# A change to a kernel

A Trainium2 kernel in Tile for eight cores. Each change is traced through the code before it is run; then its result is given, and at the end why.

## The inputs

From the reference program:

~~~python
kernel_name = 'mk_adaln_d1_jaxref_r4_d3448b'
~~~

The reference program's inputs, by name, type and shape, before any split over the cores:

~~~text
L0_attn_x: bfloat16 [2, 4096, 256]
L0_attn_f_in_proj: bfloat16 [1024, 256]
L0_attn_f_conv_w: bfloat16 [512, 1, 4]
L0_attn_f_conv_b: bfloat16 [512]
L0_attn_f_x_proj: bfloat16 [96, 512]
L0_attn_f_dt_w: bfloat16 [512, 64]
L0_attn_f_dt_b: bfloat16 [512]
L0_attn_f_A_log: bfloat16 [512, 16]
L0_attn_f_D: bfloat16 [512]
L0_attn_f_out_proj: bfloat16 [256, 512]
L0_attn_b_in_proj: bfloat16 [1024, 256]
L0_attn_b_conv_w: bfloat16 [512, 1, 4]
L0_attn_b_conv_b: bfloat16 [512]
L0_attn_b_x_proj: bfloat16 [96, 512]
L0_attn_b_dt_w: bfloat16 [512, 64]
L0_attn_b_dt_b: bfloat16 [512]
L0_attn_b_A_log: bfloat16 [512, 16]
L0_attn_b_D: bfloat16 [512]
L0_attn_b_out_proj: bfloat16 [256, 512]
L0_attn_ln_g: bfloat16 [256]
L0_attn_ln_b: bfloat16 [256]
L0_ffn_w1_w: bfloat16 [1024, 256]
L0_ffn_w1_s: bfloat16 [1024]
L0_ffn_w2_w: bfloat16 [1024, 256]
L0_ffn_w2_s: bfloat16 [1024]
L0_ffn_h1_w: bfloat16 [1024, 1024]
L0_ffn_h1_s: bfloat16 [1024]
L0_ffn_h2_w: bfloat16 [1024, 1024]
L0_ffn_h2_s: bfloat16 [1024]
L0_ffn_w3_w: bfloat16 [256, 1024]
L0_ffn_w3_s: bfloat16 [256]
L0_c: bfloat16 [2, 256]
L0_wmod: bfloat16 [256, 1536]
~~~

## The kernel

This version passes the check below.

~~~python
from concourse import mybir
import concourse.bass as bass
from concourse.kernels.custom_comms.mesh import tile_mesh_allgather_device, tile_mesh_alltoall_device
F = mybir.dt.float32
BF = mybir.dt.bfloat16
ACT = mybir.ActivationFunctionType
ALU = mybir.AluOpType
ALLC = ("core_a", "core_b", "hbm")
GROUPS = [list(range(8))]
EPS = 1e-5
NCH = 8
T = 512
def input_shard_spec():
    s = {
        "L0_attn_x": ("core_a", None, None),
        "L0_c": ("core_a", None),
        "L0_ffn_w3_w": (None, ALLC),
    }
    for n in ("w1", "w2", "h1", "h2"):
        s[f"L0_ffn_{n}_w"] = (ALLC, None)
        s[f"L0_ffn_{n}_s"] = (ALLC,)
    return s
def kernel(tc, ins, outs):
    nc = tc.nc
    V, S, G, SP = nc.vector, nc.scalar, nc.gpsimd, nc.sync
    class Counted:
        cols = 0.0
        def matmul(self, out, lhsT, rhs, **k):
            n = 1
            for d in rhs.shape[1:]:
                n *= d
            self.cols += n * rhs.shape[0] / 128
            return nc.tensor.matmul(out, lhsT, rhs, **k)
    PE = Counted()
    ins = {k: v[(slice(None),) * len(v.shape)] for k, v in ins.items()}
    out = outs[0]
    x_in = ins["L0_attn_x"][0].rearrange("(n p) m -> n p m", p=128)
    pid_sp = SP.partition_id()
    dir_sp = (pid_sp // 2) % 2
    half_sp = pid_sp % 2
    k_sp = pid_sp % 4
    pid_v = V.partition_id()
    dir_v = (pid_v // 2) % 2
    pid_a = S.partition_id()
    dir_a = (pid_a // 2) % 2
    base_a = (pid_a // 4) * 4
    from contextlib import ExitStack
    es = ExitStack()
    with es:
        pool = lambda name, bufs, **k: es.enter_context(tc.tile_pool(name=name, bufs=bufs, **k))
        cst = pool("cst", 1)
        dram = pool("dram", 1, space=bass.MemoryType.DRAM)
        dramr = pool("dramr", 2, space=bass.MemoryType.DRAM)
        w1 = pool("w1", 1)
        w2 = pool("w2", 2)
        w3 = pool("w3", 3)
        w4 = pool("w4", 4)
        wa = pool("wa", 4)
        psd = pool("psd", 2, space=bass.MemoryType.PSUM)
        psy = pool("psy", 1, space=bass.MemoryType.PSUM)
        psg = pool("psg", 3, space=bass.MemoryType.PSUM)
        def gbank(name="pg"):
            return psg.tile([128, 512], F, name=name, tag="pg")
        xin = {}
        def load_x(c):
            xt = w2.tile([128, 4, 256], BF, name="xt")
            for k in range(4):
                ti = 4 * c + k
                SP.dma_start(out=xt[:, k, :], in_=x_in[bass.ds(dir_sp * (31 - 2 * ti) + ti, 1)].rearrange("n p m -> (n p) m"))
            xin[c] = xt
        cT = cst.tile([128, 2], BF, name="cT")
        wmod = cst.tile([128, 2, 1536], BF, name="wmod")
        stg = cst.tile([128, 8, 22 * 128], BF, name="stg", tag="wall")
        sf = stg[:].rearrange("p a b -> p (a b)")
        s_ip = sf[:, 0:4096].rearrange("p (k m) -> p k m", m=256)
        s_op = sf[:, 4096:6144].rearrange("p (d h b c) -> p d h b c", d=2, h=2, b=2)
        s_xp = sf[:, 6144:7168].rearrange("p (k c) -> p k c", c=128)
        s_dw = sf[:, 7168:7680].rearrange("p (k r) -> p k r", r=64)
        s_al = sf[:, 7680:7808].rearrange("p (k r) -> p k r", r=16)
        s_cw = sf[:, 7808:7840].rearrange("p (k r) -> p k r", r=4)
        s_cb = sf[:, 7840:7848].rearrange("p (k r) -> p k r", r=1)
        s_db = sf[:, 7848:7856].rearrange("p (k r) -> p k r", r=1)
        s_D = sf[:, 7856:7864].rearrange("p (k r) -> p k r", r=1)
        W = lambda n, i: ins[f"L0_attn_{'fb'[i]}_{n}"]
        SP.dma_start(out=cT[:], in_=ins["L0_c"].rearrange("o (b p) -> p (o b)", p=128))
        for i in range(2):
            S.dma_start(out=s_ip[:, 8 * i:8 * i + 4, :], in_=W("in_proj", i)[0:512, :].rearrange("(h p) m -> p h m", p=128))
        wmod_in = ins["L0_wmod"].rearrange("(b p) e -> p b e", p=128)
        SP.dma_start(out=wmod[:, :, 0:512], in_=wmod_in[:, :, 0:512])
        for i in range(2):
            S.dma_start(out=s_cw[:, 4 * i:4 * i + 4, :], in_=W("conv_w", i).rearrange("(h p) o k -> p h (o k)", p=128))
        load_x(0)
        for i in range(2):
            S.dma_start(out=s_xp[0:96, 4 * i:4 * i + 4, :], in_=W("x_proj", i).rearrange("r (h c) -> r h c", c=128))
            SP.dma_start(out=s_ip[:, 8 * i + 4:8 * i + 8, :], in_=W("in_proj", i)[512:1024, :].rearrange("(h p) m -> p h m", p=128))
        for i in range(2):
            S.dma_start(out=s_cb[:, 4 * i:4 * i + 4, :], in_=W("conv_b", i).rearrange("(h p o) -> p h o", p=128, o=1))
            SP.dma_start(out=s_dw[:, 4 * i:4 * i + 4, :], in_=W("dt_w", i).rearrange("(h p) r -> p h r", p=128))
        for i in range(2):
            S.dma_start(out=s_db[:, 4 * i:4 * i + 4, :], in_=W("dt_b", i).rearrange("(h p o) -> p h o", p=128, o=1))
            SP.dma_start(out=s_al[:, 4 * i:4 * i + 4, :], in_=W("A_log", i).rearrange("(h p) r -> p h r", p=128))
            SP.dma_start(out=s_D[:, 4 * i:4 * i + 4, :], in_=W("D", i).rearrange("(h p o) -> p h o", p=128, o=1))
        load_x(1)
        SP.dma_start(out=wmod[:, :, 512:1536], in_=wmod_in[:, :, 512:1536])
        for i in range(2):
            for b in range(2):
                SP.dma_start(out=s_op[:, i, :, b, :], in_=W("out_proj", i)[128 * b:128 * b + 128, :].rearrange("p (h c) -> p h c", c=256))
        I = cst.tile([128, 128], BF, name="I")
        IJ = cst.tile([128, 2, 128], BF, name="IJ")
        P = cst.tile([128, 128], BF, name="P")
        mask = cst.tile([128, 32], BF, name="mask")
        G.memset(IJ[:], 1.0)
        G.affine_select(out=IJ[:, 0, :], in_=IJ[:, 0, :], compare_op=ALU.is_equal, fill=0.0, base=0, pattern=[[-1, 128]], channel_multiplier=1)
        G.affine_select(out=IJ[:, 1, :], in_=IJ[:, 1, :], compare_op=ALU.is_equal, fill=0.0, base=-127, pattern=[[1, 128]], channel_multiplier=1)
        V.tensor_copy(I[:], IJ[:, 0, :])
        V.tensor_copy(P[:], IJ[:, bass.ds(dir_v, 1), :].rearrange("p a b -> p (a b)"))
        J = IJ[:, 1, :]
        V.tensor_reduce(out=mask[:], in_=IJ[:, 0, :].rearrange("p (q j) -> p j q", q=4), op=ALU.max, axis=mybir.AxisListType.X)
        half_v = pid_v % 2
        ipx = w3.tile([128, 4, 256], BF, name="ipx", tag="h")
        ipz = w3.tile([128, 2, 256], BF, name="ipz", tag="hc")
        xp = w3.tile([96, 4, 128], BF, name="xp", tag="hc")
        dw = cst.tile([128, 2, 64], BF, name="dw")
        al = cst.tile([128, 2, 16], BF, name="al")
        opw = w3.tile([128, 512], BF, name="opw", tag="hc")
        o4 = dir_v * 4 + half_v * 2
        r4 = dir_v * 4 + 2 - half_v * 2
        o8 = dir_v * 8 + half_v * 2
        r8 = dir_v * 8 + 2 - half_v * 2
        own4 = bass.ds(o4, 2)
        oth4 = bass.ds(r4, 2)
        nh = cst.tile([128, 4], F, name="nh")
        G.memset(nh[:], -0.5)
        xns = {}
        def rstd(var_ap, n, eps, name):
            ve = w2.tile([128, 4], F, name="ve_" + name)
            V.tensor_scalar_add(ve[:, 0:n], var_ap, eps)
            rs = w2.tile([128, 4], F, name="rs_" + name)
            G.tensor_tensor(rs[:, 0:n], ve[:, 0:n], nh[:, 0:n], ALU.pow)
            return rs
        def norm(c):
            xt = xin.pop(c)
            st = w2.tile([128, 4, 6], F, name="st")
            mv = w2.tile([128, 4, 2], F, name="mv")
            for k in range(4):
                V.bn_stats(st[:, k, :], xt[:, k, :])
                if k == 1:
                    yield
            for k in range(4):
                V.bn_aggr(mv[:, k, :], st[:, k, :])
            rs = rstd(mv[:, :, 1], 4, EPS, "p")
            yield
            nm = w2.tile([128, 4], F, name="nm")
            if c >= 2:
                V.scalar_tensor_tensor(nm[:], mv[:, :, 0], -1.0, rs[:], ALU.mult, ALU.mult)
            xn = xns[c] = w1.tile([128, 4, 256], BF, name="xn")
            for k in range(4):
                if c < 2:
                    V.tensor_scalar(xn[:, k, :], xt[:, k, :], mv[:, k, 0:1], rs[:, k:k + 1], ALU.subtract, ALU.mult)
                else:
                    S.activation(xn[:, k, :], xt[:, k, :], ACT.Identity, bias=nm[:, k:k + 1], scale=rs[:, k:k + 1])
            if c + 2 < NCH:
                load_x(c + 2)
            yield
        for _ in norm(0):
            pass
        csf = cst.tile([128, 2], F, name="csf")
        S.activation(csf[:], cT[:], ACT.Silu)
        csp = cst.tile([128, 3, 2], BF, name="csp")
        r1 = cst.tile([128, 2], F, name="r1")
        r2 = cst.tile([128, 2], F, name="r2")
        V.tensor_copy(csp[:, 0], csf[:])
        V.tensor_sub(r1[:], csf[:], csp[:, 0])
        V.tensor_copy(csp[:, 1], r1[:])
        V.tensor_sub(r2[:], r1[:], csp[:, 1])
        V.tensor_copy(csp[:, 2], r2[:])
        modp = cst.tile([128, 4, 2], F, name="modp")
        def mods(i0):
            pm = gbank()
            for i in (i0, i0 + 1):
                v = (1, 0, 4, 3)[i]
                for mb in range(2):
                    n = 0
                    for part in range(3):
                        for kb in range(2):
                            PE.matmul(pm[:, i * 2 + mb:i * 2 + mb + 1], wmod[:, kb, v * 256 + mb * 128:v * 256 + mb * 128 + 128], csp[:, part, kb:kb + 1], start=(n == 0), stop=(n == 5))
                            n += 1
            V.tensor_copy(modp[:, i0:i0 + 2, :].rearrange("p a b -> p (a b)"), pm[:, 2 * i0:2 * i0 + 4])
            V.tensor_scalar_add(modp[:, i0:i0 + 1, :], modp[:, i0:i0 + 1, :], 1.0)
        mods(0)
        CA, SA, CB, SB = (lambda mb, i=i: modp[:, i, mb:mb + 1] for i in range(4))
        cwf = cst.tile([128, 16], F, name="cwf")
        cw3 = cwf[:].rearrange("p (k r) -> p k r", r=4)
        V.tensor_copy(cw3[:, 0:2], s_cw[:, own4, :])
        V.tensor_copy(cw3[:, 2:4], s_cw[:, oth4, :])
        V.tensor_copy(ipx[:, 0:2], s_ip[:, bass.ds(o8, 2), :])
        V.tensor_copy(ipx[:, 2:4], s_ip[:, bass.ds(r8, 2), :])
        dg = wa.tile([128, 16, 128], BF, name="dg", tag="a")
        for i in range(16):
            (V if i % 4 else G).tensor_scalar_mul(dg[:, i, :], I[:], cwf[:, i:i + 1])
        cbf = cst.tile([128, 4], F, name="cbf")
        V.tensor_copy(cbf[:, 0:2].unsqueeze(2), s_cb[:, own4, :])
        V.tensor_copy(cbf[:, 2:4].unsqueeze(2), s_cb[:, oth4, :])
        Wt = cst.tile([128, 4, 2, 512], BF, name="Wt")
        for tap in range(4):
            for mb in range(2):
                pw = gbank()
                for g in range(4):
                    PE.matmul(pw[:, g * 128:(g + 1) * 128], ipx[:, g, mb * 128:(mb + 1) * 128], dg[:, g * 4 + tap, :], start=True, stop=True)
                if mb == 0:
                    V.tensor_copy(Wt[:, tap, mb, :], pw[:])
                else:
                    S.copy(Wt[:, tap, mb, :], pw[:])
        dbDf = cst.tile([128, 2, 2], F, name="dbDf")
        Wz = cst.tile([128, 2, 256], BF, name="Wz")
        xpA = cst.tile([128, 4, 96], BF, name="xpA")
        dwT = cst.tile([64, 2, 128], BF, name="dwT")
        opT = cst.tile([128, 2, 256], BF, name="opT")
        Aneg = cst.tile([128, 32], F, name="Aneg")
        dD = cst.tile([128, 2, 128], BF, name="dD")
        def prep_rest():
            V.tensor_copy(xp[:, 0:2], s_xp[0:96, own4, :])
            V.tensor_copy(xp[:, 2:4], s_xp[0:96, oth4, :])
            V.tensor_copy(ipz[:], s_ip[:, bass.ds(o8 + 4, 2), :])
            V.tensor_copy(dw[:], s_dw[:, own4, :])
            V.tensor_copy(dbDf[:, 0, :].unsqueeze(2), s_db[:, own4, :])
            V.tensor_copy(dbDf[:, 1, :].unsqueeze(2), s_D[:, own4, :])
            V.tensor_copy(al[:], s_al[:, own4, :])
            V.tensor_copy(opw[:].unsqueeze(1), s_op.rearrange("p d h b c -> p (d h) (b c)")[:, bass.ds(dir_v * 2 + half_v, 1), :])
            pw = gbank()
            for mb in range(2):
                for g in range(2):
                    PE.matmul(pw[:, mb * 256 + g * 128:mb * 256 + (g + 1) * 128], ipz[:, g, mb * 128:(mb + 1) * 128], I[:], start=True, stop=True)
            V.tensor_copy(Wz[:].rearrange("p a b -> p (a b)"), pw[:])
            pw = gbank()
            pw4 = pw[:, 0:384].rearrange("p (g c) -> p g c", g=4)
            for g in range(4):
                PE.matmul(pw4[:, g, :], xp[:, g, :], I[0:96, 0:96], start=True, stop=True)
            V.tensor_copy(xpA[:], pw4)
            pw = gbank()
            for g in range(2):
                PE.matmul(pw[0:64, g * 128:(g + 1) * 128], dw[:, g, :], I[:], start=True, stop=True)
            V.tensor_copy(dwT[:].rearrange("p a b -> p (a b)"), pw[0:64, 0:256])
            pw = gbank()
            for g in range(2):
                for mb in range(2):
                    PE.matmul(pw[:, g * 256 + mb * 128:g * 256 + (mb + 1) * 128], opw[:, mb * 256 + g * 128:mb * 256 + (g + 1) * 128], I[:], start=True, stop=True)
            V.tensor_copy(opT[:].rearrange("p a b -> p (a b)"), pw[:])
            for g in range(2):
                V.tensor_scalar_mul(dD[:, g, :], I[:], dbDf[:, 1, g:g + 1])
        halo = cst.tile([128, 2, 3], BF, name="halo")
        G.memset(halo[:], 0.0)
        hl = cst.tile([128, 2, 16], F, name="hl")
        V.memset(hl[:], 0.0)
        send = cst.tile([128, 8, 256], BF, name="send")
        G.memset(send[:], 0.0)
        wown = cst.tile([128, 22 * 128], BF, name="wown", tag="ev")
        wall = cst.tile([128, 8, 22 * 128], BF, name="wall")
        modb = cst.tile([128, 4, 256], F, name="modb")
        def prep_ffn():
            wn = {}
            for n, cols in (("w1", 256), ("w2", 256), ("h1", 1024), ("h2", 1024)):
                t = (w2 if cols == 1024 else w1).tile([128, cols], BF, name=f"nat_{n}", tag={"w1": "xn2_0", "w2": "xn2_1"}.get(n, "hA"))
                SP.dma_start(out=t[:], in_=ins[f"L0_ffn_{n}_w"])
                s1 = cst.tile([128, 1], BF, name=f"s_{n}")
                SP.dma_start(out=s1[:], in_=ins[f"L0_ffn_{n}_s"].rearrange("(p o) -> p o", o=1))
                s1f = cst.tile([128, 1], F, name=f"sf_{n}")
                V.tensor_copy(s1f[:], s1[:])
                d = cst.tile([128, 128], BF, name=f"d_{n}")
                V.tensor_scalar_mul(d[:], I[:], s1f[:])
                wn[n] = (t, d)
            t3 = cst.tile([128, 2, 128], BF, name="nat_w3")
            SP.dma_start(out=t3[:], in_=ins["L0_ffn_w3_w"].rearrange("(b p) k -> p b k", p=128))
            s3 = cst.tile([128, 2], BF, name="s_w3")
            SP.dma_start(out=s3[:], in_=ins["L0_ffn_w3_s"].rearrange("(b p) -> p b", p=128))
            s3f = cst.tile([128, 2], F, name="sf_w3")
            V.tensor_copy(s3f[:], s3[:])
            d3 = cst.tile([128, 2, 128], BF, name="d_w3")
            for b in range(2):
                V.tensor_scalar_mul(d3[:, b, :], I[:], s3f[:, b:b + 1])
            blocks = []
            for n, nb in (("w1", 2), ("w2", 2), ("h1", 8), ("h2", 8)):
                t, d = wn[n]
                blocks += [(t[:, k * 128:(k + 1) * 128], d[:]) for k in range(nb)]
            blocks += [(t3[:, b, :], d3[:, b, :]) for b in range(2)]
            yield
            for i0 in range(0, 22, 4):
                bl = blocks[i0:i0 + 4]
                pw = gbank()
                for i, (l, r) in enumerate(bl):
                    PE.matmul(pw[:, i * 128:(i + 1) * 128], l, r, start=True, stop=True)
                yield
                S.copy(wown[:, i0 * 128:(i0 + len(bl)) * 128], pw[:, 0:len(bl) * 128])
            mods(2)
            yield
            tile_mesh_allgather_device(tc, wall[:], wown[:], "R P F -> S P R F", replica_groups=GROUPS, stream="w")
            yield
            csb = cst.tile([128, 3, 2, 128], BF, name="csb", tag="recv4")
            V.tensor_copy(csb[:], csp[:].unsqueeze(3).broadcast_to([128, 3, 2, 128]))
            lnt = w2.tile([128, 2, 256], BF, name="lnt", tag="th")
            for i, n in enumerate(("ln_g", "ln_b")):
                SP.dma_start(out=lnt[:, i, :], in_=ins[f"L0_attn_{n}"].rearrange("(o m) -> o m", o=1).broadcast_to([128, 256]))
            def bc(v):
                pw = gbank()
                n = 0
                for part in range(3):
                    for kb in range(2):
                        PE.matmul(pw[:, 0:256], csb[:, part, kb, :], wmod[:, kb, v * 256:(v + 1) * 256], start=(n == 0), stop=(n == 5))
                        n += 1
                return pw
            def gate(pw, dst):
                sg = w1.tile([128, 256], F, name="sg", tag="t2")
                ab = w2.tile([128, 256], F, name="ab", tag="x1_0")
                V.tensor_scalar(sg[:], pw[:, 0:256], 0.0, 2.0, ALU.is_ge, ALU.mult)
                V.tensor_scalar_add(sg[:], sg[:], -1.0)
                V.tensor_mul(ab[:], sg[:], pw[:, 0:256])
                V.scalar_tensor_tensor(dst, ab[:], 0.25, sg[:], ALU.max, ALU.mult)
            ga = w1.tile([128, 256], F, name="ga", tag="d2")
            pw = bc(2)
            yield
            gate(pw, ga[:])
            pw = bc(5)
            yield
            gate(pw, modb[:, 3, :])
            yield
            V.tensor_mul(modb[:, 0, :], ga[:], lnt[:, 0, :])
            pw = bc(1)
            yield
            V.scalar_tensor_tensor(modb[:, 1, :], pw[:, 0:256], 1.0, ga[:], ALU.add, ALU.mult)
            pw = bc(0)
            yield
            V.tensor_add(modb[:, 2, :], pw[:, 0:256], lnt[:, 1, :])
            V.tensor_mul(modb[:, 2, :], modb[:, 2, :], ga[:])
            yield
            for r in range(8):
                G.tensor_mul(wall[:, r, 20 * 128:22 * 128], wall[:, r, 20 * 128:22 * 128], modb[:, 3, :])
                yield
        ch = {}
        def prologue(c):
            d = ch[c] = {}
            xn = xns.pop(c)
            hT = w1.tile([128, 2, 3 + T], BF, name="hT")
            S.copy(hT[:, :, 0:3], halo[:])
            pts = []
            for mb in range(2):
                pt = gbank()
                pts.append(pt)
                for k in range(4):
                    PE.matmul(pt[:, k * 128:(k + 1) * 128], xn[:, k, mb * 128:(mb + 1) * 128], P[:], start=True, stop=True)
            yield
            for mb in range(2):
                S.activation(hT[:, mb, 3:], pts[mb][:], ACT.Identity, bias=SA(mb), scale=CA(mb))
            xz = w2.tile([128, 6, T], BF, name="xz")
            xi, zs = d["xi"], d["zs"] = xz[:, 0:4, :], xz[:, 4:6, :]
            for g in range(4):
                pt = gbank()
                for tap in range(4):
                    for mb in range(2):
                        PE.matmul(pt[:], Wt[:, tap, mb, g * 128:(g + 1) * 128], hT[:, mb, tap:tap + T], start=(tap == 0 and mb == 0), stop=(tap == 3 and mb == 1), skip_group_check=True)
                    if tap == 1:
                        yield
                if g == 0:
                    S.copy(halo[:], hT[:, :, T:T + 3])
                yield
                S.activation(xz[:, g, :], pt[:], ACT.Silu if c == 0 else ACT.Identity, bias=cbf[:, g:g + 1])
            pts = []
            for g in range(2):
                pt = gbank()
                pts.append(pt)
                for mb in range(2):
                    PE.matmul(pt[:], Wz[:, mb, g * 128:(g + 1) * 128], hT[:, mb, 3:3 + T], start=(mb == 0), stop=(mb == 1))
            yield
            if c == 0:
                for g in range(2):
                    S.activation(xz[:, 4 + g, :], pts[g][:], ACT.Silu)
            else:
                for g in range(2):
                    S.copy(xz[:, 4 + g, :], pts[g][:])
                xzf = xz[:].rearrange("p a b -> p (a b)")
                S.activation(xzf, xzf, ACT.Silu)
            yield
            pt = gbank()
            for g in range(4):
                PE.matmul(pt[0:96, :], xpA[:, g, :], xi[:, g, :], start=(g == 0), stop=(g == 3))
            yield
            dcs = w1.tile([96, T], BF, name="dcs")
            S.copy(dcs[:], pt[0:96, :])
            dc = d["dc"] = dramr.tile([16, T], BF, name="dcd")
            SP.dma_start(out=dc[:], in_=dcs[80:96, :])
            pts = []
            for g in range(2):
                pt = gbank()
                pts.append(pt)
                PE.matmul(pt[:], dwT[:, g, :], dcs[0:64, :], start=True, stop=True)
            yield
            dt = d["dt"] = w2.tile([128, 2, T], BF, name="dt")
            for g in range(2):
                S.activation(dt[:, g, :], pts[g][:], ACT.Softplus, bias=dbDf[:, 0, g:g + 1])
            pt2 = gbank()
            pb = pt2[:, 0:128].rearrange("p (b s) -> p b s", s=16)
            for b in range(8):
                for par in range(2):
                    PE.matmul(pb[64 * par:64 * par + 64, b, :], dcs[64:80, b::8], I[64:80, 64:80], start=True, stop=True)
            yield
            BT = w2.tile([128, 8, 8], BF, name="BT")
            pv = pt2[:, 0:128].rearrange("p (b pp r s) -> p b pp r s", b=8, pp=4, r=2)
            for par in range(2):
                (V.tensor_copy if c == 0 else S.copy)(BT[64 * par:64 * par + 64].rearrange("p b (pp s) -> p b pp s", pp=4), pv[64 * par:64 * par + 64, :, :, par, :])
            dgB = d["dgB"] = w2.tile([128, 8, 32, 8], BF, name="dgB")
            half_dgB = lambda E, b0: E.tensor_mul(dgB[:, b0:b0 + 4], mask[:].unsqueeze(1).unsqueeze(3).broadcast_to([128, 4, 32, 8]), BT[:, b0:b0 + 4].unsqueeze(2).broadcast_to([128, 4, 32, 8]))
            half_dgB(G, 0)
            u = w1.tile([128, 2, T], BF, name="u")
            for g in range(2):
                V.tensor_mul(u[:, g, :], dt[:, g, :], xi[:, g, :])
            uT = d["uT"] = w2.tile([128, 2, 8, 128], BF, name="uT")
            for g in range(2):
                pts = []
                for b0 in range(0, 8, 4):
                    pt = gbank()
                    pts.append(pt)
                    for b in range(4):
                        for par in range(2):
                            PE.matmul(pt[64 * par:64 * par + 64, b * 128:(b + 1) * 128], u[:, g, b0 + b::8], I[:], start=True, stop=True)
                if g == 0:
                    half_dgB(V if c == 0 else G, 4)
                yield
                for i, b0 in enumerate((0, 4)):
                    E = V.tensor_copy if c == 0 and g == 0 else S.copy
                    E(uT[:, g, b0:b0 + 4, :].rearrange("p a b -> p (a b)"), pts[i][:])
            yield
        recv = {}
        NP = 16 * NCH
        A_, PD_, H_, HC_, CQ_, YAC_ = {}, {}, {}, {}, {}, {}
        def idx(n):
            return n // 16, n % 8, (n // 8) % 2
        def e_cq(n):
            c, p, g = idx(n)
            t = CQ_[n] = w4.tile([128, 2, T], BF, name="Cq")
            SP.dma_start(out=t[:], in_=ch[c]["dc"][2 * p:2 * p + 2, :].unsqueeze(0).broadcast_to([128, 2, T]))
        def e_exp(n):
            c, p, g = idx(n)
            a = A_[n] = wa.tile([128, 2, T], F, name="a")
            for s in range(2):
                i = g * 16 + 2 * p + s
                S.activation(a[:, s, :], ch[c]["dt"][:, g, :], ACT.Exp, scale=Aneg[:, i:i + 1])
        def e_pd(n, warm=0):
            c, p, g = idx(n)
            par, pp = p % 2, p // 2
            uT, dgB = ch[c]["uT"], ch[c]["dgB"]
            pd = PD_[n] = psd.tile([128, T, 2], F, name="pd")
            for _ in range(warm):
                PE.matmul(pd[:, 0:256, :], I[:], Wt[:, 0, 0, :], start=True, stop=True, skip_group_check=True)
            for b in range(8):
                for q in range(2):
                    r = 64 * par + 32 * q
                    PE.matmul(pd[:, q * 256 + b:(q + 1) * 256:8, :], uT[r:r + 32, g, b, :], dgB[r:r + 32, b, :, 2 * pp:2 * pp + 2], start=True, stop=True, skip_group_check=True)
        def e_scan(n):
            c, p, g = idx(n)
            h = H_[n] = w3.tile([128, 2, T], BF, name="h")
            a, pd = A_.pop(n), PD_.pop(n)
            for s in range(2):
                V.tensor_tensor_scan(h[:, s, :], a[:, s, :], pd[:, :, s], hl[:, g, 2 * p + s:2 * p + s + 1], ALU.mult, ALU.add)
        def e_hc(n):
            c, p, g = idx(n)
            h = H_.pop(n)
            hc = HC_[n] = w3.tile([128, 2, T], BF, name="hc")
            G.tensor_mul(hc[:], h[:], CQ_.pop(n)[:])
            if c + 1 < NCH:
                G.tensor_copy(hl[:, g, 2 * p:2 * p + 2], h[:, :, T - 1])
        def e_yac(n):
            c, p, g = idx(n)
            if p == 0:
                YAC_[c, g] = psy.tile([128, T], F, name="yac")
                PE.matmul(YAC_[c, g][:], dD[:, g, :], ch[c]["xi"][:, g, :], start=True, stop=False, skip_group_check=True)
            hc = HC_.pop(n)
            for s in range(2):
                PE.matmul(YAC_[c, g][:], I[:], hc[:, s, :], start=False, stop=(p == 7 and s == 1), skip_group_check=True)
        def post(c):
            zs = ch[c]["zs"]
            yg = w1.tile([128, 2, T], BF, name="yg")
            for g in range(2):
                V.tensor_mul(yg[:, g, :], YAC_[c, g][:], zs[:, g, :])
                yield
            snd = send
            for k in range(0, 4, 2):
                po = gbank()
                for kk in range(2):
                    for g in range(2):
                        PE.matmul(po[:, kk * 256:(kk + 1) * 256], yg[:, g, (k + kk) * 128:(k + kk + 1) * 128], opT[:, g, :], start=(g == 0), stop=(g == 1))
                yield
                for kk in range(2):
                    slot = base_a + (k + kk) + dir_a * (3 - 2 * (k + kk))
                    S.copy(snd[:, bass.ds(slot, 1), :].rearrange("p a b -> p (a b)"), po[:, kk * 256:(kk + 1) * 256])
            yield
            rv = recv[c] = cst.tile([128, 8, 256], BF, name=f"recv{c}", tag=f"recv{c if c < 5 else 8 - c}")
            tile_mesh_alltoall_device(tc, rv[:], snd[:], replica_groups=GROUPS)
            yield
        def ffn(c):
            js = (c, NCH - 1 - c)
            last = c == NCH - 1
            x1s, xn2s, pfs, xos, ths = [], [], [], [], []
            for ji, j in enumerate(js):
                xo = w2.tile([128, 256], BF, name="xo")
                xos.append(xo)
                SP.dma_start(out=xo[:], in_=x_in[bass.ds(k_sp + 4 * j, 1)].rearrange("n p m -> (n p) m"))
            yield
            for ji, j in enumerate(js):
                pf = gbank()
                pfs.append(pf)
                rf, rb = recv[j], recv[NCH - 1 - j]
                for hh, (r_, M, sl) in enumerate(((rf, I[:], (0, 1, 4, 5)), (rb, J, (2, 3, 6, 7)))):
                    for n, s_ in enumerate(sl):
                        PE.matmul(pf[:, hh * 256:(hh + 1) * 256], M, r_[:, s_, :], start=(n == 0), stop=(n == 3))
            yield
            for ji in range(2):
                th = w2.tile([128, 512], BF, name="th")
                ths.append(th)
                S.activation(th[:], pfs[ji][:], ACT.Tanh, scale=0.5)
            yield
            def mixA(ji):
                xo, th = xos[ji], ths[ji]
                st = w2.tile([128, 2, 6], F, name="st2")
                mv = w2.tile([128, 2, 2], F, name="mv2")
                dd = w2.tile([128, 256], BF, name="dd")
                V.tensor_add(dd[:], th[:, 0:256], th[:, 256:512])
                V.bn_stats(st[:, 0, :], xo[:])
                V.bn_stats(st[:, 1, :], dd[:])
                for i in range(2):
                    V.bn_aggr(mv[:, i, :], st[:, i, :])
                ve = w2.tile([128, 2], F, name="ve2")
                V.tensor_scalar_add(ve[:, 0:1], mv[:, 0, 1:2], EPS)
                V.tensor_scalar_add(ve[:, 1:2], mv[:, 1, 1:2], 16 * EPS)
                rs = w2.tile([128, 2], F, name="rs2")
                G.tensor_tensor(rs[:], ve[:], nh[:, 0:2], ALU.pow)
                t3 = w2.tile([128, 256], BF, name="t3")
                G.tensor_add(t3[:], xo[:], modb[:, 2, :])
                mixd[ji] = (dd, mv, rs, t3)
            def mixB(ji):
                xo = xos[ji]
                dd, mv, rs, t3 = mixd[ji]
                t2 = w1.tile([128, 256], F, name="t2")
                V.scalar_tensor_tensor(t2[:], xo[:], mv[:, 0, 0:1], modb[:, 1, :], ALU.subtract, ALU.mult)
                V.scalar_tensor_tensor(t2[:], t2[:], rs[:, 0:1], t3[:], ALU.mult, ALU.add)
                d2 = w1.tile([128, 256], F, name="d2")
                V.scalar_tensor_tensor(d2[:], dd[:], mv[:, 1, 0:1], modb[:, 0, :], ALU.subtract, ALU.mult)
                x1 = w2.tile([128, 256], F, name="x1", tag=f"x1_{ji}")
                V.scalar_tensor_tensor(x1[:], d2[:], rs[:, 1:2], t2[:], ALU.mult, ALU.add)
                x1s.append(x1)
                st3 = w2.tile([128, 6], F, name="st3")
                mv3 = w2.tile([128, 2], F, name="mv3")
                V.bn_stats(st3[:], x1[:])
                V.bn_aggr(mv3[:], st3[:])
                mixd[ji] = (mv3, rstd(mv3[:, 1:2], 1, EPS, "f"))
            def mixC(ji):
                mv3, rs3 = mixd[ji]
                xn2 = w1.tile([128, 256], BF, name="xn2", tag=f"xn2_{ji}")
                V.tensor_scalar(xn2[:], x1s[ji][:], mv3[:, 0:1], rs3[:, 0:1], ALU.subtract, ALU.mult)
                xn2s.append(xn2)
            mixd = {}
            mixA(0)
            yield
            mixA(1)
            yield
            mixB(0)
            yield
            mixB(1)
            yield
            mixC(0)
            mixC(1)
            yield
            pt = gbank()
            for mb in range(2):
                for ji in range(2):
                    PE.matmul(pt[:, mb * 256 + ji * 128:mb * 256 + (ji + 1) * 128], xn2s[ji][:, mb * 128:(mb + 1) * 128], I[:], start=True, stop=True)
            yield
            h2 = w1.tile([128, 2, 256], BF, name="h2")
            for mb in range(2):
                V.tensor_scalar(h2[:, mb, :], pt[:, mb * 256:(mb + 1) * 256], CB(mb), SB(mb), ALU.mult, ALU.add)
            yield
            flat = lambda t, o: t[:, o:o + 2, :].rearrange("p a b -> p (a b)")
            hA = w2.tile([128, 8, 256], BF, name="hA", tag="hA")
            def l1(o, base):
                pt = gbank()
                for oo in range(2):
                    for k in range(2):
                        PE.matmul(pt[:, oo * 256:(oo + 1) * 256], wall[:, o + oo, (base + k) * 128:(base + k + 1) * 128], h2[:, k, :], start=(k == 0), stop=(k == 1))
                return pt
            if last:
                for o in range(0, 8, 2):
                    pa, pb = l1(o, 0), l1(o, 2)
                    S.activation(flat(hA, o), pa[:], ACT.Silu)
                    V.tensor_mul(flat(hA, o), flat(hA, o), pb[:])
            else:
                for o in range(0, 8, 4):
                    pts = [l1(o, 0), l1(o + 2, 0)]
                    yield
                    for i in range(2):
                        S.copy(flat(hA, o + 2 * i), pts[i][:])
                hAf = hA[:].rearrange("p a b -> p (a b)")
                S.activation(hAf, hAf, ACT.Silu)
                for o in range(0, 8, 4):
                    pts = [l1(o, 2), l1(o + 2, 2)]
                    yield
                    for i in range(2):
                        V.tensor_mul(flat(hA, o + 2 * i), flat(hA, o + 2 * i), pts[i][:])
                yield
            for base in (4, 12):
                hB = w2.tile([128, 8, 256], BF, name="hB", tag="hA")
                for o in range(0, 8, 2):
                    pt = gbank()
                    for oo in range(2):
                        for k in range(8):
                            PE.matmul(pt[:, oo * 256:(oo + 1) * 256], wall[:, o + oo, (base + k) * 128:(base + k + 1) * 128], hA[:, k, :], start=(k == 0), stop=(k == 7))
                    if last:
                        S.activation(flat(hB, o), pt[:], ACT.Gelu)
                    else:
                        yield
                        S.copy(flat(hB, o), pt[:])
                if not last:
                    hBf = hB[:].rearrange("p a b -> p (a b)")
                    S.activation(hBf, hBf, ACT.Gelu)
                    yield
                hA = hB
            y = w1.tile([128, 2, 256], BF, name="y")
            pt = gbank()
            for ji in range(2):
                for k in range(8):
                    PE.matmul(pt[:, ji * 256:(ji + 1) * 256], hA[:, k, ji * 128:(ji + 1) * 128], wall[:, k, 20 * 128:22 * 128], start=(k == 0), stop=(k == 7))
            yield
            for ji in range(2):
                V.tensor_add(y[:, ji, :], pt[:, ji * 256:(ji + 1) * 256], x1s[ji][:])
            yield
            ev = cst.tile([128, 8, 512], BF, name="ev", tag="ev")
            tile_mesh_allgather_device(tc, ev[:], y[:].rearrange("p a b -> p (a b)"), "R P F -> S P R F", replica_groups=GROUPS, stream="y")
            yield
            for b in range(2):
                for ji, j in enumerate(js):
                    SP.dma_start(out=out[b, 512 * j:512 * (j + 1), :].rearrange("(k p) m -> p k m", p=128), in_=ev[:, 4 * b:4 * b + 4, ji * 256:(ji + 1) * 256])
            yield
        def run(g):
            for _ in g:
                pass
        NORM = [-13, -11, -10]
        PRO = [-1, 0, 1, 2, 3, 4, 5, 6, 7, 8, 9, 10, 11, 12, 13, 14, 15]
        POST = [-6.5, 1.5, 2, 3, 4, 5]
        FFN = [1, 7, 8, 9, 10, 11, 12, 13, 14, 14.5, 15, 16, 17, 18, 19, 20, 20, 21, 22, 23, 24, 25, 26, 27, 30, 31, 31.5, 33, 39]
        FFN6 = [1, 7, 8, 9, 10, 11, 12, 13, 14, 14.5, 15, 16, 17, 18, 19, 19, 19, 20, 20, 21, 22, 22, 23, 23, 24, 25, 25.5, 26, 32]
        FFN7 = [1, 7, 7, 8, 9, 9, 10, 11, 11, 11.5, 12, 13, 14, 15, 16, 17, 18, 19, 20, 21, 22, 23, 24, 25, 26, 27, 27.5, 28, 35]
        PREP = [3, 5, 6, 8, 10, 13, 14, 15, 24, 26, 27, 28, 30, 31, 32, 35] + [64 + x for x in (1, 2, 3, 4, 5, 6, 7, 8, 9)]
        sched = {}
        def plan(g, base, slots):
            for x in slots:
                sched.setdefault(base + x, []).append(g)
        M = mybir.EngineType
        with tc.manual_schedule(engines={M.Activation, M.PE, M.DVE, M.Pool}):
            p0 = prologue(0)
            for _ in range(3):
                next(p0)
            prep_rest()
            run(norm(1))
            for _ in range(11):
                next(p0)
            S.activation(Aneg[:], al[:].rearrange("p a b -> p (a b)"), ACT.Exp)
            V.tensor_scalar_mul(Aneg[:], Aneg[:], -1.0)
            next(p0)
            next(p0)
            plan(p0, 1, [0])
            for c in range(NCH):
                base = 16 * c
                if c > 0:
                    plan(post(c - 1), base, POST)
                if c + 1 < NCH:
                    plan(prologue(c + 1), base, PRO if c else [0] + PRO[1:])
                if c + 2 < NCH:
                    plan(norm(c + 2), base + 16, NORM)
                if c >= 5:
                    plan(ffn(c - 1), base, FFN if c < 6 else FFN6 if c < 7 else FFN7)
            plan(prep_ffn(), 0, PREP)
            fin = post(NCH - 1)
            plan(fin, NP, POST[:1])
            for n in range(3):
                e_cq(n)
            e_exp(0)
            e_exp(1)
            e_exp(2)
            e_pd(0)
            for i in range(NP):
                for g_ in sched.pop(i - 0.5, []):
                    next(g_, None)
                warm = max(0, min(2, round((2150 - PE.cols) / 512))) if i else 0
                if i + 1 < NP:
                    e_pd(i + 1, warm)
                PE.cols = 0.0
                if i >= 2:
                    e_yac(i - 2)
                e_scan(i)
                e_hc(i)
                if i + 3 < NP:
                    e_cq(i + 3)
                for g_ in sched.pop(i, []):
                    next(g_, None)
                if i + 3 < NP:
                    e_exp(i + 3)
            e_yac(NP - 2)
            e_yac(NP - 1)
            rest = [g_ for k in sorted(sched) for g_ in sched[k]]
            fs = [g_ for g_ in rest if g_ is not fin]
            run(fin)
            for g_ in fs:
                next(g_, None)
            run(ffn(NCH - 1))
~~~

## The check

Each version is built for the chip and then run in the instruction-level simulator with its race detector on. The run must end, and the outputs must be finite and agree with the reference within bounds. A version can fail by a data race, a semaphore race, a deadlock, NaN or inf, wrong values, a read of memory that it has not written, or a refusal by the build. The simulator fills memory that was never written with NaN and refuses most reads of bytes that still belong to an earlier tile. Tile gives a tile its slot at its first write; tiles of one tag take their slots in the order in which the code first writes them, while other ready work may be reordered; a deadlock over slots is found when the kernel is built.

## Change 1, to the kernel above

~~~diff
--- before.py
+++ after.py
@@ -259,29 +259,30 @@
         modb = cst.tile([128, 4, 256], F, name="modb")
         def prep_ffn():
             wn = {}
+            dall = w1.tile([128, 4, 128], BF, name="dall", tag="t2")
             for n, cols in (("w1", 256), ("w2", 256), ("h1", 1024), ("h2", 1024)):
-                t = (w2 if cols == 1024 else w1).tile([128, cols], BF, name=f"nat_{n}", tag={"w1": "xn2_0", "w2": "xn2_1"}.get(n, "hA"))
+                t = (w3 if cols == 1024 else w1).tile([128, cols], BF, name=f"nat_{n}", tag={"w1": "xn2_0", "w2": "xn2_1"}.get(n, "hA"))
                 SP.dma_start(out=t[:], in_=ins[f"L0_ffn_{n}_w"])
                 s1 = cst.tile([128, 1], BF, name=f"s_{n}")
                 SP.dma_start(out=s1[:], in_=ins[f"L0_ffn_{n}_s"].rearrange("(p o) -> p o", o=1))
                 s1f = cst.tile([128, 1], F, name=f"sf_{n}")
                 V.tensor_copy(s1f[:], s1[:])
-                d = cst.tile([128, 128], BF, name=f"d_{n}")
-                V.tensor_scalar_mul(d[:], I[:], s1f[:])
+                d = dall[:, len(wn), :]
+                V.tensor_scalar_mul(d, I[:], s1f[:])
                 wn[n] = (t, d)
-            t3 = cst.tile([128, 2, 128], BF, name="nat_w3")
+            t3 = w2.tile([128, 2, 128], BF, name="nat_w3", tag="dd")
             SP.dma_start(out=t3[:], in_=ins["L0_ffn_w3_w"].rearrange("(b p) k -> p b k", p=128))
             s3 = cst.tile([128, 2], BF, name="s_w3")
             SP.dma_start(out=s3[:], in_=ins["L0_ffn_w3_s"].rearrange("(b p) -> p b", p=128))
             s3f = cst.tile([128, 2], F, name="sf_w3")
             V.tensor_copy(s3f[:], s3[:])
-            d3 = cst.tile([128, 2, 128], BF, name="d_w3")
+            d3 = w1.tile([128, 2, 128], BF, name="d_w3", tag="d2")
             for b in range(2):
                 V.tensor_scalar_mul(d3[:, b, :], I[:], s3f[:, b:b + 1])
             blocks = []
             for n, nb in (("w1", 2), ("w2", 2), ("h1", 8), ("h2", 8)):
                 t, d = wn[n]
-                blocks += [(t[:, k * 128:(k + 1) * 128], d[:]) for k in range(nb)]
+                blocks += [(t[:, k * 128:(k + 1) * 128], d) for k in range(nb)]
             blocks += [(t3[:, b, :], d3[:, b, :]) for b in range(2)]
             yield
             for i0 in range(0, 22, 4):
@@ -339,7 +340,7 @@
         def prologue(c):
             d = ch[c] = {}
             xn = xns.pop(c)
-            hT = w1.tile([128, 2, 3 + T], BF, name="hT")
+            hT = w1.tile([128, 2, 3 + T], BF, name="hT", tag="hT")
             S.copy(hT[:, :, 0:3], halo[:])
             pts = []
             for mb in range(2):
@@ -409,7 +410,7 @@
             dgB = d["dgB"] = w2.tile([128, 8, 32, 8], BF, name="dgB")
             half_dgB = lambda E, b0: E.tensor_mul(dgB[:, b0:b0 + 4], mask[:].unsqueeze(1).unsqueeze(3).broadcast_to([128, 4, 32, 8]), BT[:, b0:b0 + 4].unsqueeze(2).broadcast_to([128, 4, 32, 8]))
             half_dgB(G, 0)
-            u = w1.tile([128, 2, T], BF, name="u")
+            u = w1.tile([128, 2, T], BF, name="u", tag="hT")
             for g in range(2):
                 V.tensor_mul(u[:, g, :], dt[:, g, :], xi[:, g, :])
             uT = d["uT"] = w2.tile([128, 2, 8, 128], BF, name="uT")
@@ -511,12 +512,14 @@
                 for hh, (r_, M, sl) in enumerate(((rf, I[:], (0, 1, 4, 5)), (rb, J, (2, 3, 6, 7)))):
                     for n, s_ in enumerate(sl):
                         PE.matmul(pf[:, hh * 256:(hh + 1) * 256], M, r_[:, s_, :], start=(n == 0), stop=(n == 3))
-            yield
+                if ji == 0:
+                    yield
             for ji in range(2):
                 th = w2.tile([128, 512], BF, name="th")
                 ths.append(th)
                 S.activation(th[:], pfs[ji][:], ACT.Tanh, scale=0.5)
-            yield
+                if ji == 0:
+                    yield
             def mixA(ji):
                 xo, th = xos[ji], ths[ji]
                 st = w2.tile([128, 2, 6], F, name="st2")
@@ -578,7 +581,7 @@
                 V.tensor_scalar(h2[:, mb, :], pt[:, mb * 256:(mb + 1) * 256], CB(mb), SB(mb), ALU.mult, ALU.add)
             yield
             flat = lambda t, o: t[:, o:o + 2, :].rearrange("p a b -> p (a b)")
-            hA = w2.tile([128, 8, 256], BF, name="hA", tag="hA")
+            hA = w3.tile([128, 8, 256], BF, name="hA", tag="hA")
             def l1(o, base):
                 pt = gbank()
                 for oo in range(2):
@@ -605,12 +608,14 @@
                         V.tensor_mul(flat(hA, o + 2 * i), flat(hA, o + 2 * i), pts[i][:])
                 yield
             for base in (4, 12):
-                hB = w2.tile([128, 8, 256], BF, name="hB", tag="hA")
+                hB = w3.tile([128, 8, 256], BF, name="hB", tag="hA")
                 for o in range(0, 8, 2):
                     pt = gbank()
                     for oo in range(2):
+                        if oo and not last:
+                            yield
                         for k in range(8):
-                            PE.matmul(pt[:, oo * 256:(oo + 1) * 256], wall[:, o + oo, (base + k) * 128:(base + k + 1) * 128], hA[:, k, :], start=(k == 0), stop=(k == 7))
+                            PE.matmul(pt[:, oo * 256:(oo + 1) * 256], wall[:, o + oo, (base + k) * 128:(base + k + 1) * 128], hA[:, k, :], start=(k == 0), stop=(k == 7), skip_group_check=True)
                     if last:
                         S.activation(flat(hB, o), pt[:], ACT.Gelu)
                     else:
@@ -624,8 +629,10 @@
             y = w1.tile([128, 2, 256], BF, name="y")
             pt = gbank()
             for ji in range(2):
+                if ji and not last:
+                    yield
                 for k in range(8):
-                    PE.matmul(pt[:, ji * 256:(ji + 1) * 256], hA[:, k, ji * 128:(ji + 1) * 128], wall[:, k, 20 * 128:22 * 128], start=(k == 0), stop=(k == 7))
+                    PE.matmul(pt[:, ji * 256:(ji + 1) * 256], hA[:, k, ji * 128:(ji + 1) * 128], wall[:, k, 20 * 128:22 * 128], start=(k == 0), stop=(k == 7), skip_group_check=True)
             yield
             for ji in range(2):
                 V.tensor_add(y[:, ji, :], pt[:, ji * 256:(ji + 1) * 256], x1s[ji][:])
@@ -640,12 +647,12 @@
         def run(g):
             for _ in g:
                 pass
-        NORM = [-13, -11, -10]
+        NORM = [-7, -5, -3]
         PRO = [-1, 0, 1, 2, 3, 4, 5, 6, 7, 8, 9, 10, 11, 12, 13, 14, 15]
         POST = [-6.5, 1.5, 2, 3, 4, 5]
-        FFN = [1, 7, 8, 9, 10, 11, 12, 13, 14, 14.5, 15, 16, 17, 18, 19, 20, 20, 21, 22, 23, 24, 25, 26, 27, 30, 31, 31.5, 33, 39]
-        FFN6 = [1, 7, 8, 9, 10, 11, 12, 13, 14, 14.5, 15, 16, 17, 18, 19, 19, 19, 20, 20, 21, 22, 22, 23, 23, 24, 25, 25.5, 26, 32]
-        FFN7 = [1, 7, 7, 8, 9, 9, 10, 11, 11, 11.5, 12, 13, 14, 15, 16, 17, 18, 19, 20, 21, 22, 23, 24, 25, 26, 27, 27.5, 28, 35]
+        FFN = [1, 7, 8, 9, 10, 11, 12, 13, 13.5, 14, 15, 16, 18, 19, 20, 21, 22, 23, 24, 25, 26, 27, 28, 30, 31, 32, 33, 33, 34, 35, 35, 36, 38, 39, 39.5, 41, 47]
+        FFN6 = [1, 7, 8, 9, 10, 11, 12, 13, 13.5, 14, 15, 16, 18, 19, 20, 20, 21, 21, 22, 23, 23, 24, 25, 27, 27, 28, 28, 29, 29, 30, 30, 31, 32, 32, 32, 32, 40]
+        FFN7 = [1, 7, 8, 9, 10, 11, 12, 13, 13.5] + [16] * 30
         PREP = [3, 5, 6, 8, 10, 13, 14, 15, 24, 26, 27, 28, 30, 31, 32, 35] + [64 + x for x in (1, 2, 3, 4, 5, 6, 7, 8, 9)]
         sched = {}
         def plan(g, base, slots):
~~~

### Trace

1. The hunks in order.
 - `prep_ffn`: `dall` takes `w1` tag `"t2"`. `nat_h1`/`nat_h2` move to `w3` tag `"hA"`, `nat_w3` to `w2` tag `"dd"` and `d_w3` to `w1` tag `"d2"`.
 - `prologue`: `hT` and `u` now share `w1` tag `"hT"`, with one slot.
 - `ffn`: the yields around `pf` and `th` move inside their loops. `hA`/`hB` move to `w3`, which has three slots. The `hB` loop gains a yield before `oo == 1` and the `y` loop one before `ji == 1`, both when not `last`.
 - Schedules: `NORM`, `FFN`, `FFN6` and `FFN7` are rewritten.

2. Space. `hA` goes from two slots to three, which adds 8·256·2 = 4096 B. The four `d_*` tiles leave (4·256 = 1024 B), as do `nat_w3` (512 B), `d_w3` (512 B) and `u` (2·512·2 = 2048 B). These removals also total 4096 B. `dall` is 1024 B, the size of `t2`; `nat_w3` is 512 B, the size of `dd`; `d_w3` is 512 B inside the 1024 B of `d2`. `u` fits in `hT`'s 2060 B. The net growth is zero.

3. Does a borrowed slot get a new owner while its old tile is still needed? `dall` and `d_w3` are last read in `for i0 in range(0, 22, 4)`. `sg` (`"t2"`) and `ga` (`"d2"`) are first written only after the allgather, later in the same generator. `nat_w3` is read in that same loop, before any `dd`. `d = dall[:, len(wn), :]` gives indices 0 to 3, because `wn[n]` is assigned afterwards. Each index is written by `V.tensor_scalar_mul` before it is read.

4. `hT` and `u` in one slot. `hT` is last read by the `Wz` matmuls (next 10) and `u` is first written in next 15, so `u` only waits for finished reads. The last reads of `u` are the g=1 matmuls in next 16. `prologue(c+1)` runs its 17 nexts at slots 16c-1 to 16c+15, so next 16 is at 16c+14. `prologue(c+2)` writes `hT` at 16c+15. For chunk 0, sixteen nexts of `p0` run before the loop, and `prologue(1)` starts at slot 0. The reads of `u` come first in the code each time, so this sharing makes no cycle.

5. `NORM = [-7, -5, -3]`. `norm` has three yields, and `xns[c]` is set in the third next, at base-3. The prologue that pops it starts at base-1. For `norm(2)` the slots are 9, 11 and 13, and `prologue(2)` starts at 15. The single `xn` slot was last read by the previous prologue at its first next, 15 slots before that (16 from `prologue(3)` on). The order holds.

6. PSUM banks with a half-written tile held over a yield. The `pg` tag has three slots. Take the chunk at base 96: `ffn(4)` (base 80) opens a tile at offset 7 and finishes it at offset 8. At 8 the prologue opens the `Wz` pair while `pf0` of `ffn(5)` is held, so four tiles are wanted. `pf0` is released by its `Tanh`, which needs only `pf0`. `ffn(4)`'s tile is completed first in that slot's list, because its plan was entered in an earlier trip. No release needs a later `pg` tile, so no cycle appears.

7. Do the two halves still accumulate correctly? Each half has its own `start` at k=0 and `stop` at k=7, on disjoint 256-column ranges. The second `start` clears the bits of the whole bank × quadrants, not the data, as the Trainium skill's page on PSUM states. The first half is complete by then and is never added to again. The values stand, and `skip_group_check=True` covers the group check.

8. Do the schedules have as many slots as `ffn` has yields? Work after the last scheduled `next` is never emitted, so this must be counted. Old `ffn` when not `last`:
 - `xo` 1, `pf` 2, `th` 3, `mixA` 4 and 5, `mixB` 6 and 7, `mixC` 8, `pt` 9, `h2` 10;
 - `l1` 11 to 14, and one more 15;
 - two bases of 4+1 yields, reaching 25;
 - `y` matmuls 26, add 27, allgather 28, output DMA 29.
 
 The old `FFN` has 29 entries and so has the old `FFN6`, so the count agrees with the passing code.

9. New `ffn`. The `pf` and `th` moves keep one yield each (`if ji == 0:`), so the count is still 15 after `l1`. Each base now yields twice for each of four `o` and once after Gelu, which is 9, so the two bases reach 33. The `y` loop yields at `if ji and not last:`, which is 34. The yield after the `y` matmuls is 35, after the add 36, after the allgather 37 and after the output DMA 38.

10. New `FFN`, counted: 1, 7, 8, 9, 10 (5); 11, 12, 13, 13.5, 14 (10); 15, 16, 18, 19, 20 (15); 21, 22, 23, 24, 25 (20); 26, 27, 28, 30, 31 (25); 32, 33, 33, 34, 35 (30); 35, 36, 38, 39, 39.5 (35); 41, 47 (37). There are 37 entries.

 New `FFN6`: 1, 7, 8, 9, 10 (5); 11, 12, 13, 13.5, 14 (10); 15, 16, 18, 19, 20 (15); 20, 21, 21, 22, 23 (20); 23, 24, 25, 27, 27 (25); 28, 28, 29, 29, 30 (30); 30, 31, 32, 32, 32 (35); 32, 40 (37). It also has 37.

 `FFN7` has 9 + 30 = 39, which is enough for 38.

11. Which code is left out? The 37th `next` runs `tile_mesh_allgather_device(... stream="y")` and stops at the yield behind it. The lines `SP.dma_start(out=out[b, 512 * j:512 * (j + 1), :]...` lie between yields 37 and 38.

12. Does a drain at the end supply the missing step? `ffn(4)` has base 80 and its last slot is 127, popped inside `for i in range(NP)`. `ffn(5)` has base 96; its slots 128 (four times) and 136 remain for `rest`. There, `for g_ in fs: next(g_, None)` advances once per entry, not to the end. After the loop, only `fin` and `ffn(NCH - 1)` go through `run`. Neither `ffn(4)` nor `ffn(5)` gets a 38th `next`.

13. Consequence. `ffn(4)` covers js = (4, 3) and `ffn(5)` covers (5, 2). For both `b`, rows 1024 to 3071 of `out` have no writer. `ffn(6)` writes 6 and 1, and `ffn(7)` writes 7 and 0, so nothing else fills the gap. The gathered `ev` is simply unread, and the next `ev` can still take the slot, so the run should end. Never-written memory holds NaN in the simulator, so half the output rows would be NaN.

14. Weighing. Space, slot sharing, norm order and accumulation close. The missing step for two of the four `ffn` trips is certain on every schedule. The forecast is non-finite output. If the output buffer were prefilled with finite values, the same gap would show as wrong values instead.

Verdict before the run: it produces NaN or inf (chance of passing: 4 in 100).

### Result

The version deadlocked.

~~~text
concourse.bass_interp.DeadlockException: Deadlock detected!
Tile y_6909 (needed by I-6927, InstTensorTensor from kernel.py::638) is waiting for a slot of tag 'y' (without tag= or offset=, a tile's tag is its name) of pool 'w1' (bufs=1); all of that tag's slots are held by y_6688.
If the tiles on a line above must be live at the same time, raise bufs= for their tag or give some of them another tag.
Core 0, ins I-6928, InstTensorTensor from kernel.py::638 deadlocked waiting for instruction I-6927, InstTensorTensor from kernel.py::638 to start in instruction I-6928
Core 0, ins I-6934, InstRemoteDMABroadcastHostgenTriggerAnt from custom_comms/mesh.py::144 deadlocked waiting for instruction I-6927, InstTensorTensor from kernel.py::638 to complete in instruction I-6934
Core 0, ins I-6934, InstRemoteDMABroadcastHostgenTriggerAnt from custom_comms/mesh.py::144 deadlocked waiting for instruction I-6928, InstTensorTensor from kernel.py::638 to complete in instruction I-6934
Core 0, ins I-6935, InstRemoteWaitInc from custom_comms/mesh.py::156 deadlocked waiting for instruction I-6934, InstRemoteDMABroadcastHostgenTriggerAnt from custom_comms/mesh.py::144 to complete in instruction I-6935
Core 0, ins I-6936, InstDMACopy from kernel.py::645 deadlocked waiting for instruction I-6935, InstRemoteWaitInc from custom_comms/mesh.py::156 to complete in instruction I-6936
Core 0, ins I-6937, InstDMACopy from kernel.py::645 deadlocked waiting for instruction I-6935, InstRemoteWaitInc from custom_comms/mesh.py::156 to complete in instruction I-6937
Core 0, ins I-6942, InstRemoteDMABroadcastHostgenTriggerAnt from custom_comms/mesh.py::135 deadlocked waiting for instruction I-6935, InstRemoteWaitInc from custom_comms/mesh.py::156 to start in instruction I-6942
Core 0, ins I-6943, InstRegis
~~~

## Trying a fix

Message: `y_6909`, needed by the `V.tensor_add` I-6927, waits for the one `y` slot, held by `y_6688`. The message is cut. Recounted, `ffn` yields 38 times, but `FFN` and `FFN6` have 37 entries. `FFN6` puts nexts 33 to 36 at 128 and the allgather, next 37, at 136. `FFN7` puts thirty nexts at 128. So `ffn(5)` writes its `y`, `ffn(6)` wants that slot, and the allgather that reads the first `y` is emitted afterwards; I-6942 is likely its signal. The rewritten schedules set this off. The repair must put both last nexts of `ffn(5)` before `ffn(6)`: at 136 its output DMA would still follow the write of the next single-slot `ev`. `FFN` also lacks next 38; entry 48 supplies it first at 128, leaving earlier steps in place.

~~~diff
--- before.py
+++ after.py
@@ -651,6 +651,6 @@
         PRO = [-1, 0, 1, 2, 3, 4, 5, 6, 7, 8, 9, 10, 11, 12, 13, 14, 15]
         POST = [-6.5, 1.5, 2, 3, 4, 5]
-        FFN = [1, 7, 8, 9, 10, 11, 12, 13, 13.5, 14, 15, 16, 18, 19, 20, 21, 22, 23, 24, 25, 26, 27, 28, 30, 31, 32, 33, 33, 34, 35, 35, 36, 38, 39, 39.5, 41, 47]
-        FFN6 = [1, 7, 8, 9, 10, 11, 12, 13, 13.5, 14, 15, 16, 18, 19, 20, 20, 21, 21, 22, 23, 23, 24, 25, 27, 27, 28, 28, 29, 29, 30, 30, 31, 32, 32, 32, 32, 40]
+        FFN = [1, 7, 8, 9, 10, 11, 12, 13, 13.5, 14, 15, 16, 18, 19, 20, 21, 22, 23, 24, 25, 26, 27, 28, 30, 31, 32, 33, 33, 34, 35, 35, 36, 38, 39, 39.5, 41, 47, 48]
+        FFN6 = [1, 7, 8, 9, 10, 11, 12, 13, 13.5, 14, 15, 16, 18, 19, 20, 20, 21, 21, 22, 23, 23, 24, 25, 27, 27, 28, 28, 29, 29, 30, 30, 31, 32, 32, 32, 32, 32, 32]
         FFN7 = [1, 7, 8, 9, 10, 11, 12, 13, 13.5] + [16] * 30
         PREP = [3, 5, 6, 8, 10, 13, 14, 15, 24, 26, 27, 28, 30, 31, 32, 35] + [64 + x for x in (1, 2, 3, 4, 5, 6, 7, 8, 9)]
~~~

Both lists then have 38 entries. At 128 `ffn(4)` stores its rows, `ffn(5)` gathers and stores, and only then does `ffn(6)` take `y` and `ev`. Rows 1024 to 3071 get their writer. No tile grows, and every earlier `next` keeps its place. The remaining risk is a fault behind the deadlock, in the tail through `ffn(7)` or in values of the split accumulations; the counted order there shows no cycle. Chance of passing: 88 in 100.

The patched version passed the check.

The pass bears out that the order was the fault: the gather of `ffn(5)` stood at key 136, behind the nexts of `ffn(6)` at key 128. The patch cures it and gives up the later slot for the last `ffn(5)` steps. "must put both last nexts" is too strong: the output DMA is on `SP`, which `manual_schedule` does not list, so code order alone does not block it. Starting the 16s of `FFN7` later was another place. Calling I-6942 "likely its signal" was an inference; the patched version was not run on a chip.

## Why change 1 failed

The deciding rule comes from the message and the check: a tag with one slot serves one tile until its readers finish, so no reader may be queued behind work that waits for the next tile's first write. Here the gather of `ffn(5)` came in the code after the gather of `ffn(6)`, which waits for the new `y`. That the listed engines keep code order is read from `tc.manual_schedule(engines=...)`. Before the change, the gather of `ffn(5)` stood at slot 122 and the first write of `y` in `ffn(6)` at 139.5.

On a chip. The build stops while the instructions are being ordered, so no program exists and nothing reaches a chip.

The trace in hindsight. Step 13 went wrong: "the next `ev` can still take the slot, so the run should end". It looked at `ev` and assumed that nothing else was held. `y = w1.tile(...)`, with `w1 = pool("w1", 1)`, was not traced. Step 14 was wrong for the same reason: it took slot sharing as closed and forecast non-finite output from a run that could not end.

Steps 9 to 12 had the numbers: 38 yields, 37 entries, and `ffn(5)` at 128 four times and at 136. Step 12 did not merge these with the 30 entries of `FFN7` that fall on the same key. Laying out `sorted(sched)` would have put the `y` add of `ffn(6)` before the gather that reads the old `y`.

The fault that the trace named, no output DMA for `ffn(4)` and `ffn(5)`, does stand in the failing code, but the deadlock came first and its effect was not run. In the patched version 38 yields meet 38 entries in `FFN` and `FFN6`, so it is gone.

To carry over. When yields or slot lists of interleaved generators change, match yields to entries, then merge the lists of the overlapping generators. For each tag whose slots are all taken, above all a one-slot tag, check that no reader of the tile whose slot is needed is queued behind work that waits for the next first write. On engines that keep code order, issuing that reader first is the plain way.
